# Reordering the two-batch lead-in: layer norm, residual, router and key-value steps of the first batches across all engines

A Trainium2 kernel in raw Bass, reviewed for correctness before it was run.

## The reference

~~~python
import numpy as np
import jax
import jax.numpy as jnp
def _softmax(x, axis=-1):
    return jax.nn.softmax(x, axis=axis)
def _gelu(x):
    return jax.nn.gelu(x, approximate=True)
def _silu(x):
    return jax.nn.silu(x)
def _sigmoid(x):
    return jax.nn.sigmoid(x)
def _layernorm(x, axis=-1, eps=1e-05):
    m = jnp.mean(x, axis=axis, keepdims=True)
    v = jnp.var(x, axis=axis, keepdims=True)
    return (x - m) / jnp.sqrt(v + eps)
def _scatter_add(tgt, idx, src, axis=0):
    return tgt.at[idx].add(src)
def _segment_sum(src, seg, n):
    return jax.ops.segment_sum(src, seg, n)
kernel_name = 'mk_hybrid_d1_jaxref_r8_0067f2'
def setup_inputs(seed: int=0):
    np.random.seed(seed)
    _w = jnp.asarray
    def _L0_attn_a_setup():
        import jax, jax.numpy as jnp
        import numpy as np
        FOCUS = 3
        EPS = 1e-06
        def _norm_last(t):
            return t / jnp.sum(t, axis=-1, keepdims=True)
        key = jax.random.key(seed)
        ks = jax.random.split(key, 6)
        B, N, C = (4, 512, 128)
        s = 0.02
        return {'x': jax.random.normal(ks[0], (B, N, C), jnp.float32), 'w_qkv': jax.random.normal(ks[1], (3 * C, C), jnp.float32) * s, 'w_proj': jax.random.normal(ks[2], (C, C), jnp.float32) * s, 'b_proj': jax.random.normal(ks[3], (C,), jnp.float32) * s, 'w_dwc': jax.random.normal(ks[4], (C, 3), jnp.float32) * s, 'b_dwc': jax.random.normal(ks[5], (C,), jnp.float32) * s}
    _L0_attn_a_in = _L0_attn_a_setup()
    def _L0_attn_b_setup():
        import jax, jax.numpy as jnp
        import numpy as np
        TAU_INV = 0.5
        V_TH = 1.0
        DECAY = 0.9
        ATAN_ALPHA = 2.0
        LN_EPS = 1e-05
        @jax.custom_vjp
        def spike(x):
            return (x >= 0.0).astype(x.dtype)
        def _spike_fwd(x):
            return (spike(x), x)
        def _spike_bwd(x, g):
            sg = ATAN_ALPHA * 0.5 / (1.0 + (jnp.pi * 0.5 * ATAN_ALPHA * x) ** 2)
            return (g * sg,)
        spike.defvjp(_spike_fwd, _spike_bwd)
        def lif_step(v, x_t):
            v = v + (x_t - v) * TAU_INV
            s = spike(v - V_TH)
            v = v * (1.0 - s)
            return (v, s)
        def lif_scan(x):
            xT = jnp.swapaxes(x, 0, 1)
            _, sT = jax.lax.scan(lif_step, jnp.zeros_like(xT[0]), xT)
            return jnp.swapaxes(sT, 0, 1)
        def layernorm(x, g, b):
            mu = jnp.mean(x, axis=-1, keepdims=True)
            var = jnp.mean((x - mu) ** 2, axis=-1, keepdims=True)
            return (x - mu) * jax.lax.rsqrt(var + LN_EPS) * g + b
        def srwkv_forward(x, Wr, Wk, Wv, Wo, W1, b1, W2, b2, ln1_g, ln1_b, ln2_g, ln2_b):
            residual = x
            R = jnp.einsum('btd,ed->bte', x, Wr)
            K = jnp.einsum('btd,ed->bte', x, Wk)
            V = jnp.einsum('btd,ed->bte', x, Wv)
            RT = jnp.swapaxes(R, 0, 1)
            KT = jnp.swapaxes(K, 0, 1)
            VT = jnp.swapaxes(V, 0, 1)
            B, _, D = x.shape
            z = jnp.zeros((B, D), dtype=x.dtype)
            def step(carry, inp):
                h, vr, vk, vv = carry
                r_in, k_in, v_in = inp
                vr, r = lif_step(vr, r_in)
                vk, k = lif_step(vk, k_in)
                vv, v = lif_step(vv, v_in)
                h = h * DECAY + k * v
                y = r * h
                return ((h, vr, vk, vv), y)
            _, yT = jax.lax.scan(step, (z, z, z, z), (RT, KT, VT))
            attn_out = jnp.einsum('tbd,ed->bte', yT, Wo)
            x1 = layernorm(residual + attn_out, ln1_g, ln1_b)
            h1 = jnp.einsum('btd,fd->btf', x1, W1) + b1
            s1 = lif_scan(h1)
            h2 = jnp.einsum('btf,df->btd', s1, W2) + b2
            ffn_out = lif_scan(h2)
            return layernorm(x1 + ffn_out, ln2_g, ln2_b)
        key = jax.random.key(seed)
        ks = jax.random.split(key, 8)
        B, T, D, F = (8, 128, 128, 512)
        s_d = 1.0 / np.sqrt(D)
        s_f = 1.0 / np.sqrt(F)
        return {'x': jax.random.normal(ks[0], (B, T, D), jnp.float32), 'Wr': jax.random.normal(ks[1], (D, D), jnp.float32) * s_d, 'Wk': jax.random.normal(ks[2], (D, D), jnp.float32) * s_d, 'Wv': jax.random.normal(ks[3], (D, D), jnp.float32) * s_d, 'Wo': jax.random.normal(ks[4], (D, D), jnp.float32) * s_d, 'W1': jax.random.normal(ks[5], (F, D), jnp.float32) * s_d, 'b1': jnp.zeros((F,), jnp.float32), 'W2': jax.random.normal(ks[6], (D, F), jnp.float32) * s_f, 'b2': jnp.zeros((D,), jnp.float32), 'ln1_g': jnp.ones((D,), jnp.float32), 'ln1_b': jnp.zeros((D,), jnp.float32), 'ln2_g': jnp.ones((D,), jnp.float32), 'ln2_b': jnp.zeros((D,), jnp.float32)}
    _L0_attn_b_in = _L0_attn_b_setup()
    def _L0_ffn_setup():
        import jax, jax.numpy as jnp
        import numpy as np
        DIM = 128
        HID = 256
        E = 8
        K = 2
        key = jax.random.key(seed)
        ks = jax.random.split(key, 5)
        s_in = 1.0 / np.sqrt(DIM)
        s_hid = 1.0 / np.sqrt(HID)
        x = jax.random.normal(ks[0], (2, 256, DIM), dtype=jnp.float32)
        Wg = jax.random.uniform(ks[1], (DIM, E), minval=-s_in, maxval=s_in, dtype=jnp.float32)
        W1 = jax.random.uniform(ks[2], (E, DIM, HID), minval=-s_in, maxval=s_in, dtype=jnp.float32)
        W3 = jax.random.uniform(ks[3], (E, DIM, HID), minval=-s_in, maxval=s_in, dtype=jnp.float32)
        W2 = jax.random.uniform(ks[4], (E, HID, DIM), minval=-s_hid, maxval=s_hid, dtype=jnp.float32)
        return {'x': x, 'Wg': Wg, 'W1': W1, 'W3': W3, 'W2': W2}
    _L0_ffn_in = _L0_ffn_setup()
    _d = {'L0_attn_a_x': _L0_attn_a_in['x'], 'L0_attn_a_w_qkv': _L0_attn_a_in['w_qkv'], 'L0_attn_a_w_proj': _L0_attn_a_in['w_proj'], 'L0_attn_a_b_proj': _L0_attn_a_in['b_proj'], 'L0_attn_a_w_dwc': _L0_attn_a_in['w_dwc'], 'L0_attn_a_b_dwc': _L0_attn_a_in['b_dwc'], 'L0_attn_b_Wr': _L0_attn_b_in['Wr'], 'L0_attn_b_Wk': _L0_attn_b_in['Wk'], 'L0_attn_b_Wv': _L0_attn_b_in['Wv'], 'L0_attn_b_Wo': _L0_attn_b_in['Wo'], 'L0_attn_b_W1': _L0_attn_b_in['W1'], 'L0_attn_b_b1': _L0_attn_b_in['b1'], 'L0_attn_b_W2': _L0_attn_b_in['W2'], 'L0_attn_b_b2': _L0_attn_b_in['b2'], 'L0_attn_b_ln1_g': _L0_attn_b_in['ln1_g'], 'L0_attn_b_ln1_b': _L0_attn_b_in['ln1_b'], 'L0_attn_b_ln2_g': _L0_attn_b_in['ln2_g'], 'L0_attn_b_ln2_b': _L0_attn_b_in['ln2_b'], 'L0_ffn_Wg': _L0_ffn_in['Wg'], 'L0_ffn_W1': _L0_ffn_in['W1'], 'L0_ffn_W3': _L0_ffn_in['W3'], 'L0_ffn_W2': _L0_ffn_in['W2']}
    _x0 = _d['L0_attn_a_x']
    _d['L0_attn_a_x'] = jax.random.normal(jax.random.fold_in(jax.random.key(seed), 1), (8, 512, 128), dtype=_x0.dtype)
    del _x0
    return _d
def reference(L0_attn_a_x, L0_attn_a_w_qkv, L0_attn_a_w_proj, L0_attn_a_b_proj, L0_attn_a_w_dwc, L0_attn_a_b_dwc, L0_attn_b_Wr, L0_attn_b_Wk, L0_attn_b_Wv, L0_attn_b_Wo, L0_attn_b_W1, L0_attn_b_b1, L0_attn_b_W2, L0_attn_b_b2, L0_attn_b_ln1_g, L0_attn_b_ln1_b, L0_attn_b_ln2_g, L0_attn_b_ln2_b, L0_ffn_Wg, L0_ffn_W1, L0_ffn_W3, L0_ffn_W2):
    def _L0_attn_a_ref(x, w_qkv, w_proj, b_proj, w_dwc, b_dwc):
        import jax, jax.numpy as jnp
        import numpy as np
        FOCUS = 3
        EPS = 1e-06
        def _norm_last(t):
            return t / jnp.sum(t, axis=-1, keepdims=True)
        B, N, C = x.shape
        H = 16
        d = C // H
        qkv = jnp.einsum('bnc,oc->bno', x, w_qkv).reshape(B, N, 3, H, d)
        qkv = jnp.transpose(qkv, (2, 0, 3, 1, 4))
        q, k, v = (qkv[0], qkv[1], qkv[2])
        q = _norm_last(jax.nn.relu(q) + EPS)
        k = _norm_last(jax.nn.relu(k) + EPS)
        q = _norm_last(q ** FOCUS)
        k = _norm_last(k ** FOCUS)
        kv = jnp.einsum('bhnd,bhne->bhde', k, v)
        z = 1.0 / (jnp.einsum('bhnd,bhd->bhn', q, k.sum(axis=2)) + EPS)
        out = jnp.einsum('bhnd,bhde,bhn->bhne', q, kv, z)
        out = jnp.transpose(out, (0, 2, 1, 3)).reshape(B, N, C)
        xp = jnp.pad(out, ((0, 0), (1, 1), (0, 0)))
        conv = xp[:, 0:N, :] * w_dwc[:, 0] + xp[:, 1:N + 1, :] * w_dwc[:, 1] + xp[:, 2:N + 2, :] * w_dwc[:, 2] + b_dwc
        out = out + conv
        return jnp.einsum('bnc,oc->bno', out, w_proj) + b_proj
    def _L0_attn_b_ref(x, Wr, Wk, Wv, Wo, W1, b1, W2, b2, ln1_g, ln1_b, ln2_g, ln2_b):
        import jax, jax.numpy as jnp
        import numpy as np
        TAU_INV = 0.5
        V_TH = 1.0
        DECAY = 0.9
        ATAN_ALPHA = 2.0
        LN_EPS = 1e-05
        @jax.custom_vjp
        def spike(x):
            return (x >= 0.0).astype(x.dtype)
        def _spike_fwd(x):
            return (spike(x), x)
        def _spike_bwd(x, g):
            sg = ATAN_ALPHA * 0.5 / (1.0 + (jnp.pi * 0.5 * ATAN_ALPHA * x) ** 2)
            return (g * sg,)
        spike.defvjp(_spike_fwd, _spike_bwd)
        def lif_step(v, x_t):
            v = v + (x_t - v) * TAU_INV
            s = spike(v - V_TH)
            v = v * (1.0 - s)
            return (v, s)
        def lif_scan(x):
            xT = jnp.swapaxes(x, 0, 1)
            _, sT = jax.lax.scan(lif_step, jnp.zeros_like(xT[0]), xT)
            return jnp.swapaxes(sT, 0, 1)
        def layernorm(x, g, b):
            mu = jnp.mean(x, axis=-1, keepdims=True)
            var = jnp.mean((x - mu) ** 2, axis=-1, keepdims=True)
            return (x - mu) * jax.lax.rsqrt(var + LN_EPS) * g + b
        def srwkv_forward(x, Wr, Wk, Wv, Wo, W1, b1, W2, b2, ln1_g, ln1_b, ln2_g, ln2_b):
            residual = x
            R = jnp.einsum('btd,ed->bte', x, Wr)
            K = jnp.einsum('btd,ed->bte', x, Wk)
            V = jnp.einsum('btd,ed->bte', x, Wv)
            RT = jnp.swapaxes(R, 0, 1)
            KT = jnp.swapaxes(K, 0, 1)
            VT = jnp.swapaxes(V, 0, 1)
            B, _, D = x.shape
            z = jnp.zeros((B, D), dtype=x.dtype)
            def step(carry, inp):
                h, vr, vk, vv = carry
                r_in, k_in, v_in = inp
                vr, r = lif_step(vr, r_in)
                vk, k = lif_step(vk, k_in)
                vv, v = lif_step(vv, v_in)
                h = h * DECAY + k * v
                y = r * h
                return ((h, vr, vk, vv), y)
            _, yT = jax.lax.scan(step, (z, z, z, z), (RT, KT, VT))
            attn_out = jnp.einsum('tbd,ed->bte', yT, Wo)
            x1 = layernorm(residual + attn_out, ln1_g, ln1_b)
            h1 = jnp.einsum('btd,fd->btf', x1, W1) + b1
            s1 = lif_scan(h1)
            h2 = jnp.einsum('btf,df->btd', s1, W2) + b2
            ffn_out = lif_scan(h2)
            return layernorm(x1 + ffn_out, ln2_g, ln2_b)
        return srwkv_forward(x, Wr, Wk, Wv, Wo, W1, b1, W2, b2, ln1_g, ln1_b, ln2_g, ln2_b)
    def _L0_ffn_ref(x, Wg, W1, W3, W2):
        import jax, jax.numpy as jnp
        import numpy as np
        DIM = 128
        HID = 256
        E = 8
        K = 2
        orig_shape = x.shape
        xt = x.reshape(-1, x.shape[-1])
        T = xt.shape[0]
        scores = xt @ Wg
        ew, ei = jax.lax.top_k(scores, K)
        ew = jax.nn.softmax(ew, axis=-1)
        combine = jnp.zeros((T, E), dtype=xt.dtype)
        combine = combine.at[jnp.arange(T)[:, None], ei].add(ew)
        out = jnp.zeros_like(xt)
        for e in range(E):
            h = jax.nn.silu(xt @ W1[e]) * (xt @ W3[e])
            out = out + combine[:, e:e + 1] * (h @ W2[e])
        return out.reshape(orig_shape)
    x = L0_attn_a_x
    x = x + _L0_attn_a_ref(_layernorm(x, axis=-1), L0_attn_a_w_qkv, L0_attn_a_w_proj, L0_attn_a_b_proj, L0_attn_a_w_dwc, L0_attn_a_b_dwc)
    x = x + _L0_ffn_ref(_layernorm(x, axis=-1), L0_ffn_Wg, L0_ffn_W1, L0_ffn_W3, L0_ffn_W2)
    x = x + _L0_attn_b_ref(_layernorm(x, axis=-1), L0_attn_b_Wr, L0_attn_b_Wk, L0_attn_b_Wv, L0_attn_b_Wo, L0_attn_b_W1, L0_attn_b_b1, L0_attn_b_W2, L0_attn_b_b2, L0_attn_b_ln1_g, L0_attn_b_ln1_b, L0_attn_b_ln2_g, L0_attn_b_ln2_b)
    x = x + _L0_ffn_ref(_layernorm(x, axis=-1), L0_ffn_Wg, L0_ffn_W1, L0_ffn_W3, L0_ffn_W2)
    return x
_drawn_inputs = setup_inputs
def setup_inputs(seed=0):
    import zlib
    import numpy as np
    out = dict(_drawn_inputs(seed))
    spreads = {'L0_attn_b_b1': (0.0, 0.1),
     'L0_attn_b_b2': (0.0, 0.1),
     'L0_attn_b_ln1_g': (1.0, 0.2),
     'L0_attn_b_ln1_b': (0.0, 0.1),
     'L0_attn_b_ln2_g': (1.0, 0.2),
     'L0_attn_b_ln2_b': (0.0, 0.1)}
    factors = {'L0_attn_a_w_qkv': 6.881,
     'L0_attn_a_w_proj': 5.187,
     'L0_attn_a_w_dwc': 8.0,
     'L0_attn_a_b_dwc': 8.0,
     'L0_attn_b_Wr': 8.0,
     'L0_attn_b_Wk': 8.0,
     'L0_attn_b_Wv': 8.0,
     'L0_attn_b_Wo': 8.0}
    for name, (base, spread) in spreads.items():
        noise = np.random.default_rng([zlib.crc32(name.encode()), seed]).standard_normal(out[name].shape)
        drawn = base * np.exp(spread * noise) if base else spread * noise
        out[name] = jnp.asarray(drawn.astype(out[name].dtype))
    for name, factor in factors.items():
        out[name] = (out[name] * factor).astype(out[name].dtype)
    return out
~~~

## The kernel before

This version passed the check below.

Parts that the change does not touch are left out, as marked.

~~~python
import concourse.bass as bass
from concourse import mybir
from contextlib import ExitStack
from collections import namedtuple
LayerNorm = namedtuple("LayerNorm", "stats mv var rstd has_var has_rstd")
Stages = namedtuple("Stages", "load hand ffn fin scan")
Unit = namedtuple("Unit", "no routed tiles place")
class Steps:
    def __init__(self, eng, sem):
        self.eng, self.sem, self.n, self.base = eng, sem, 0, 0
    def did(self, instruction):
        instruction.then_inc(self.sem, 1)
        self.n += 1
    def settle(self, wait=None):
        if wait:
            wait(self.eng, self.sem, self.base + self.n)
        else:
            self.eng.wait_ge(self.sem, self.base + self.n)
def rounds(eng, steps, start, end, body, each=0):
    before = steps.n
    with eng.Fori(start, end) as i:
        steps.base = (i - start) * each
# ... lines 23 to 25 left out
def peeled(eng, steps, start, end, body):
    before = steps.n
    body(start)
    rounds(eng, steps, start + 1, end, body, steps.n - before)
def is_first(i):
    return isinstance(i, int) and i == 0
def build_program(nc, dram):
# ... lines 33 to 36 left out
    ALU = mybir.AluOpType
    ACT = mybir.ActivationFunctionType
    AX = mybir.AxisListType.X
    x_in_dram, out_dram = dram["x"], dram["out"]
    B, N, C = x_in_dram.shape
    P = 128
    TILES = N // P
    E, _, HID = dram["W1"].shape
    CHUNKS = HID // P
    F = dram["lif_w1"].shape[1]
    FCH = F // P
    HEADS, HD = 16, 8
    TOP = 2
    LN_EPS, ATT_EPS = 1e-5, 1e-6
    V_TH, DECAY, HALF = 1.0, 0.9, 0.5
    STEPS = P // B
    SUBS = N // STEPS
    PER = 4
    COLS = (3 + FCH + 1) * B
    SCORES = slice(3 * P, 3 * P + TILES * E)
    CA, CB, CC = 0, 3 * B, (3 + FCH) * B
    LAG_C, LAG_G = 4, 5
    ctx = ExitStack()
    with ctx:
        def sb(name, shape, dt=fp32):
            return ctx.enter_context(nc.sbuf_tensor(name, shape, dt))
        def sem(name):
            return ctx.enter_context(nc.semaphore(name))
# ... lines 65 to 155 left out
        def bank(name):
            return ctx.enter_context(nc.psum_tensor(name, [P, 512], fp32))
        up_banks = [[bank("up_a1"), bank("up_a3")], [bank("up_b1"), bank("up_b3")]]
        down_bank = bank("down_bank")
        side0, side1, side2 = bank("side0"), bank("side1"), bank("side2")
        signals = """
            load_w load_c x_loaded zeros hi_split lo_split
            up_ready silu_done gated down_ready y_weighted sum_started added
            xT_ps hi_done lo_done router_ps scores_done lead_done tanh_done top_done comb_done
            xn_done xnT_ps xnT_done qkv_ps qkv_out qk_first cubed cubes_summed cubes_inverse qk_done kv_ps kv_masked qT_ps qT_done
            att_ps z_added z_inverse att_done conv_mid conv_done proj_ps xb_done res_done resn_done
            z_done x2_stored z_stored
            zT_ps zT_done rkv_ps in_a y_done wo_ps x1p_done x1n_done x1T_ps x1T_done lif1_ps in_b
# ... lines 169 to 173 left out
        x2_dram = nc.dram_tensor("x2_scratch", (B, N, C), fp32, kind="Internal").ap()
        z_dram = nc.dram_tensor("z_scratch", (B, N, C), fp32, kind="Internal").ap()
# ... lines 176 to 178 left out
        LOADS_W, LOADS_C = 11, 8
        GROUPS = SUBS // PER
# ... lines 181 to 185 left out
        ALL = range(TILES)
        HALVES = ALL[:TILES // 2], ALL[TILES // 2:]
        EARLY = [Unit(B - 2, B - 2, HALVES[0], 0), Unit(B - 1, B - 1, HALVES[0], 1)]
        LATE = [Unit(B, B - 2, HALVES[1], 0), Unit(B + 1, B - 1, HALVES[1], 1)]
        UNITS = B + len(LATE)
        LATE_ENDS = [PER * (k + 1) + 2 for k in range(len(LATE))]
# ... lines 192 to 199 left out
        def span(u):
            return slice(u.tiles[0] * P, (u.tiles[-1] + 1) * P)
        def part(t, u):
            return t[:, u.tiles[0]:u.tiles[-1] + 1]
        def first_half(lead_in, slot, end, expert, closing, rest, loop):
            for a, c in ((0, None), (1, 0)):
                for k in range(E):
                    slot(k, a, c)
                    if c == 0:
                        lead_in(k)
                end(a, c, lambda: None)
            def batch(b):
                known = isinstance(b, int)
                a = None if known and b + 2 >= B else b + 2
                c = None if known and b + 1 >= B else b + 1
                u = unit_of_batch(b)
                for e in range(E):
                    expert(u, e, lambda: slot(e, a, c))
                    rest(b, e)
                end(a, c, lambda: closing(u))
            batch(0)
            loop(1, B - 2, batch)
            batch(B - 2)
            batch(B - 1)
        def stages(t):
            if not isinstance(t, int):
                return Stages(load=True, hand=True, ffn=True, fin=True, scan=True)
            return Stages(load=t + 1 < SUBS, hand=0 <= t - 1 < SUBS, ffn=0 <= t - 3 < SUBS,
                           fin=0 <= t - LAG_G < SUBS, scan=0 <= t < SUBS + LAG_C)
        def upto(n):
            return min(n, SUBS) if isinstance(n, int) else n
        def expert_before(u, e):
            if e:
                return u, e - 1
            if isinstance(u.no, int) and u.no <= UNITS:
                return (LATE[u.no - B - 1], E - 1) if u.no > B else None
            return Unit(u.no - 1, u.routed - 1, ALL, 0), E - 1
        def spiking_block(sub, loop, experts, finish):
            sub(-1, PER - 1, -1, stages(-1), None, None)
            sub(0, 0, -1, stages(0), None, None)
            def unit(j):
                return LATE[j] if isinstance(j, int) and j < 2 else unit_of_group(j - 2)
            def group(j):
                known = isinstance(j, int)
                u = unit(j)
                for i in range(PER):
                    t = j * PER + 1 + i
                    coming = None if i < PER - 1 or (known and j == 0) else B - 1 + j
                    sub(t, (1 + i) % PER, j, stages(t), (u, 2 * i), coming)
            for j in range(3):
# ... lines 250 to 259 left out
        def _(sp):
# ... lines 261 to 267 left out
            def load_x(b):
                if not is_first(b):
                    sp.wait_ge(s.xn_done, b)
                    sp.wait_ge(s.xb_done, b)
# ... lines 272 to 308 left out
            def load_z(c, slot):
                if not isinstance(c, int) or c >= PER:
                    sp.wait_ge(s.x1p_done, c - PER + 1)
                sp.dma_start(tile(z_ring[:, slot]), by_time(z_dram, c)).then_inc(z_loaded[slot], 16)
            def load_x2(c, slot):
                if not isinstance(c, int) or c >= PER:
                    sp.wait_ge(s.x3_done, c - PER + 1)
                sp.dma_start(tile(x2_ring[:, slot]), by_time(x2_dram, c)).then_inc(x2_loaded[slot], 16)
# ... lines 317 to 347 left out
        def _(pe):
# ... lines 349 to 353 left out
            def up(u, e, chunks=range(CHUNKS)):
                if e == 0:
                    pe.wait_ge(s.lo_done, u.routed + 1)
                for c in chunks:
                    if not (is_first(u.no) and e == 0):
                        pe.wait_ge(s.gated, u.no * 2 * E + 2 * e + c - 1)
                    for k in range(2):
# ... lines 361 to 366 left out
            def down(u, e, half=None):
                tiles = u.tiles if half is None else split(u.tiles)[half]
                if not half:
                    pe.wait_ge(s.gated, u.no * 2 * E + 2 * e + 2)
                    if not (is_first(u.no) and e == 0):
                        pe.wait_ge(s.y_weighted, u.no * E + e)
                for j in tiles:
# ... lines 374 to 376 left out
                if half != 0:
                    last.then_inc(s.down_ready, 1)
            def router_in(m, bank):
                for j in range(TILES):
                    last = nc.tensor.transpose(bank[:, j * P:(j + 1) * P], resn[:, j], ident[:])
                last.then_inc(s.xT_ps, 1)
            def router(m):
                pe.wait_ge(s.lo_done, m + 1)
                for j in range(TILES):
# ... lines 386 to 389 left out
            def t_x(b):
                pe.wait_ge(s.xn_done, b + 1)
                if not is_first(b):
                    pe.wait_ge(s.z_added, b)
                for j in range(TILES):
                    last = nc.tensor.transpose(side0[:, j * P:(j + 1) * P], xn[:, j], ident[:])
                last.then_inc(s.xnT_ps, 1)
            def qkv(b, tiles):
                pe.wait_ge(s.xnT_done, b + 1)
                for j in tiles:
                    if j >= 2:
                        pe.wait_ge(s.qkv_out, b * TILES + j - 1)
                    elif j == 1 and not is_first(b):
                        pe.wait_ge(s.att_done, b)
                    mm((side1, side2)[j % 2][:, 0:3 * C], xnT[:, j * P:(j + 1) * P], qkv_w[:],
                       start=True, stop=True).then_inc(s.qkv_ps, 1)
            def kv(b):
                pe.wait_ge(s.qk_done, b + 1)
                for j in range(TILES):
                    k_tile = qk[:, j, HEADS:2 * HEADS].rearrange("p h d -> p (h d)")
                    last = mm(side0[:, 0:C + 1], k_tile, v_one[:, j], start=(j == 0), stop=(j == TILES - 1))
                last.then_inc(s.kv_ps, 1)
                if not is_first(b):
                    pe.wait_ge(s.res_done, b)
                for j in range(TILES):
# ... lines 415 to 417 left out
            def attend(b):
                pe.wait_ge(s.kv_masked, b + 1)
                pe.wait_ge(s.qT_done, b + 1)
                if not is_first(b):
                    pe.wait_ge(s.scores_done, b)
                mm(side0[:, 0:N], ks_m[:], qT[:], start=True, stop=True)
                mm(side2[:, 0:N], kv_m[:], qT[:], start=True, stop=True).then_inc(s.att_ps, 1)
            def project(b, following):
                pe.wait_ge(s.conv_done, b + 1)
                if following is not None:
                    pe.wait_ge(s.qkv_out, (following + 1) * TILES)
                for j in range(TILES):
                    last = mm(side1[:, j * C:(j + 1) * C], conv[:, j * P:(j + 1) * P], proj_w[:],
                              start=True, stop=True)
                last.then_inc(s.proj_ps, 1)
            def slot(k, a, c):
                if k == 0 and c is not None:
                    attend(c)
                if k == 1 and a is not None:
                    t_x(a)
                if k == 2 and a is not None:
                    qkv(a, (0, 1))
                if k == 3 and a is not None:
                    qkv(a, (2, 3))
                if k == 4 and c is not None:
                    project(c, a)
            def end(a, c, closing):
                if a is not None:
                    kv(a)
                if c is not None:
                    pe.wait_ge(s.resn_done, c + 1)
                    router_in(c, side2)
                closing()
                if c is not None:
                    if a is not None:
                        pe.wait_ge(s.kv_masked, a + 1)
                    router(c)
            def expert(u, e, beside):
                up(u, e)
                if e:
                    down(u, e - 1)
                beside()
            def lead_in(k):
                if k == 3:
                    pe.wait_ge(s.load_w, 16 * LOADS_W)
                if k == E - 1:
                    pe.wait_ge(s.lo_split, 2)
            def loop(start, last, batch):
                with pe.Fori(start, last) as b:
                    batch(b)
            pe.wait_ge(s.load_c, 16 * LOADS_C)
            first_half(lead_in, slot, end, expert, lambda u: down(u, E - 1), lambda b, e: None, loop)
# ... lines 470 to 480 left out
            def rkv(t, on, r):
# ... lines 482 to 484 left out
                if r is not None:
                    pe.wait_ge(s.scores_done, r + 1)
                for k in range(3):
                    last = mm(side0[:, k * P:(k + 1) * P], rkv_w[:, k], zT[:], start=True, stop=True)
# ... lines 489 to 497 left out
            def lif1(t, q, on):
                pe.wait_ge(s.x1T_done, t)
                if on.ffn:
                    pe.wait_ge(s.in_c, t - 2)
                elif t > 1:
                    pe.wait_ge(s.in_b, t - 1)
                for k in range(FCH):
                    last = mm(side2[:, k * P:(k + 1) * P], lif1_w[:, k * P:(k + 1) * P], x1T_ring[:, (q - 1) % PER],
                              start=True, stop=True)
                last.then_inc(s.lif1_ps, 1)
            def lif2(t):
# ... lines 509 to 514 left out
                for k in range(FCH):
                    for part in range(3):
                        last = mm(side2[:, 0:P], lif2_part[:, 2 - part, k], s1[:, k],
                                  start=(k == 0 and part == 0), stop=(k == FCH - 1 and part == 2))
                last.then_inc(s.lif2_ps, 1)
            def sub(t, q, j, on, experts, coming):
                if isinstance(t, int) and t < 0:
                    pe.wait_ge(s.scores_done, B)
                u, e = experts or (None, None)
                r = u.routed if e == 0 and not is_late(u) else None
                if experts:
# ... lines 526 to 534 left out
                if r is not None:
                    if on.load:
                        pe.wait_ge(s.zT_done, t + 2)
                    if on.fin:
                        pe.wait_ge(s.g_copied, t - LAG_G + 1)
                    router(r)
                if on.load:
                    rkv(t, on, r)
# ... lines 543 to 550 left out
                if coming is not None:
                    pe.wait_ge(s.x3n_done, (coming - B + 1) * PER)
                    pe.wait_ge(s.x1T_done, upto(t))
                    router_in(coming, side1)
                if on.hand:
                    lif1(t, q, on)
                if experts:
                    down(u, e, 1)
            def experts(u, e):
                up(u, e)
                down(*expert_before(u, e))
                if e == 0:
                    pe.wait_ge(s.in_a, SUBS)
                    pe.wait_ge(s.g_copied, SUBS)
                    router(u.routed)
            def loop(start, end, group):
                peeled(pe, Steps(pe, None), start, end, group)
            spiking_block(sub, loop, experts, lambda u: down(u, E - 1))
        @block.scalar
        def _(act):
            st = Steps(act, s.act_steps)
            activation = nc.scalar.activation
            def silus(u, e):
                for c in range(CHUNKS):
                    act.wait_ge(s.up_ready, u.no * 4 * E + 4 * e + 2 * c + 1)
                    if not (is_first(u.no) and e == 0):
                        act.wait_ge(s.gated, u.no * 2 * E + 2 * e + c - 1)
                    activation(silu[:, c, span(u)], up_banks[c][0][:, span(u)], ACT.Silu).then_inc(s.silu_done, 1)
            def copy_scores(m):
                act.wait_ge(s.router_ps, m + 1)
                if not is_first(m):
                    act.wait_ge(s.comb_done, m)
                activation(scores[:].rearrange("p j e -> p (j e)"), side0[:, SCORES], ACT.Copy)\
                 .then_inc(s.scores_done, 1)
            def start_sum(u, phase1):
                if phase1:
                    act.wait_ge(s.res_done, u.routed + 1)
                else:
                    act.wait_ge(s.x3_done, (u.routed - B + 1) * PER)
                if not is_first(u.no):
                    act.wait_ge(s.added, (u.no - 1) * E + 1)
                activation(first[:, u.place], res[:], ACT.Copy).then_inc(s.sum_started, 1)
            def weigh(u, e):
                act.wait_ge(s.down_ready, u.no * E + e + 1)
                if not (is_first(u.no) and e < 2):
                    act.wait_ge(s.added, u.no * E + e - 1)
                if e == 0:
# ... lines 598 to 601 left out
                last.then_inc(s.y_weighted, 1)
            def router_hi(m, bank):
                act.wait_ge(s.xT_ps, m + 1)
                activation(x_hi[:, place_of(m)], bank[:, 0:N], ACT.Copy).then_inc(s.hi_done, 1)
            def top_weights(m):
                act.wait_ge(s.lead_done, m + 1)
                activation(lead_tanh[:], lead[:], ACT.Tanh, scale=0.5).then_inc(s.tanh_done, 1)
                act.wait_ge(s.tanh_done, m + 1)
                for k in range(TOP):
# ... lines 611 to 615 left out
            def copy_qkv(b, tiles):
                if not is_first(b):
                    act.wait_ge(s.qT_ps, b)
                for j in tiles:
                    act.wait_ge(s.qkv_ps, b * TILES + j + 1)
                    ps = (side1, side2)[j % 2]
                    activation(qk[:, j].rearrange("p h d -> p (h d)"), ps[:, 0:2 * C], ACT.Relu)
                    activation(v_one[:, j, 0:C], ps[:, 2 * C:3 * C], ACT.Copy).then_inc(s.qkv_out, 1)
            def copy_qT(b):
                act.wait_ge(s.qT_ps, b + 1)
                activation(qT[:], side1[:, 0:N], ACT.Copy).then_inc(s.qT_done, 1)
            def conv_centre(b):
                act.wait_ge(s.att_done, b + 1)
                activation(conv[:], att[:, 1:N + 1], ACT.Identity, scale=centre_w[:, 0:1],
                           bias=cols[:, DWB:DWB + 1]).then_inc(s.conv_mid, 1)
            act.wait_ge(s.load_c, 16 * LOADS_C)
            activation(half_b1[:], cols[:, B1:B1 + FCH], ACT.Copy, scale=HALF)
            activation(half_b2[:], cols[:, B2:B2 + 1], ACT.Copy, scale=HALF)
            st.did(activation(centre_w[:], cols[:, DW + 1:DW + 2], ACT.Copy, bias=1.0))
            st.settle()
            def slot(k, a, c):
                if k == 1 and a is not None:
                    copy_xT(a)
                if k == 2 and a is not None:
                    copy_qkv(a, (0, 1))
                if k == 3 and a is not None:
                    copy_qkv(a, (2, 3))
            def end(a, c, closing):
                if a is not None:
                    copy_qT(a)
                if c is not None:
                    router_hi(c, side2)
                closing()
                if c is not None:
                    copy_scores(c)
            def expert(u, e, beside):
                silus(u, e)
                if e:
                    weigh(u, e - 1)
                else:
                    start_sum(u, True)
                if e == 2 and not (isinstance(u.no, int) and u.no + 1 >= B):
                    conv_centre(u.no + 1)
                if e == 0:
                    top_weights(u.routed)
                beside()
            def lead_in(k):
                if k == 1:
                    conv_centre(0)
                if k == 0:
                    act.wait_ge(s.load_w, 16 * LOADS_W)
                    activation(gate_hi[:], gate_f[:], ACT.Copy)
                    for e in range(E):
# ... lines 669 to 678 left out
            def sub(t, q, j, on, experts, coming):
                u, e = experts or (None, None)
                r = u.routed if e == 0 and not is_late(u) else None
                if experts:
# ... lines 683 to 694 left out
                if r is not None:
                    copy_scores(r)
                if on.load:
                    act.wait_ge(s.rkv_ps, t + 2)
# ... lines 699 to 701 left out
                if on.ffn:
                    act.wait_ge(s.lif2_ps, t - 2)
                    fill(t, q, CC, B, side2[:, 0:P], bias=half_b2[:, 0:1]).then_inc(s.in_c, 1)
                if on.hand:
                    act.wait_ge(s.x1T_ps, t)
# ... lines 707 to 710 left out
                if coming is not None:
                    router_hi(coming, side1)
                if on.hand:
                    act.wait_ge(s.lif1_ps, t)
                    for k in range(FCH):
                        last = fill(t, q, CB + k * B, B, side2[:, k * P:(k + 1) * P], bias=half_b1[:, k:k + 1])
                    last.then_inc(s.in_b, 1)
                if experts:
                    weigh(u, e)
            def experts(u, e):
                silus(u, e)
                weigh(*expert_before(u, e))
                if e == 0:
                    start_sum(u, False)
                    copy_scores(u.routed)
                    top_weights(u.routed)
            def spiking_loop(start, end, group):
# ... lines 728 to 730 left out
        def _(pool):
# ... lines 732 to 742 left out
            g.memset(h_decay[:, :, 0:1], 0.0).then_inc(s.zeros, 1)
            def rstd(ln, k):
                wait_apart(pool, ln.has_var, k + 1)
                st.did(g.tensor_scalar(ln.var[:], ln.mv[:, :, 1], LN_EPS, None, ALU.add))
                st.settle()
                n = ln.var.shape[1]
                g.tensor_tensor(ln.rstd[:], ln.var[:], minus_half[:, 0:n], ALU.pow).then_inc(ln.has_rstd, 1)
            def add(u, e, phase1):
                pool.wait_ge(s.y_weighted, u.no * E + e + 1)
                if e == 0:
                    pool.wait_ge(s.sum_started, u.routed + 1)
                if not (is_first(u.no) and e == 0):
                    pool.wait_ge(s.added, u.no * E + e)
                last = e == E - 1
                if last:
                    if phase1 or is_late(u) or (isinstance(u.no, int) and u.no == UNITS):
                        if not is_first(u.no):
                            pool.wait_ge(s.x2_stored, 16 * u.no)
                            pool.wait_ge(s.z_done, u.no)
                    else:
                        pool.wait_ge(s.out_stored, (u.no - UNITS) * 16 * PER)
                source = acc if e else first[:, u.place]
                g.tensor_tensor(part(moe_out if last else acc, u), part(source, u), part(weighted[:, e % 2], u),
                                ALU.add).then_inc(s.added, 1)
            def add_bias(b):
                pool.wait_ge(s.x_loaded, 16 * (b + 1))
                if not is_first(b):
                    pool.wait_ge(s.res_done, b)
                for j in range(TILES):
                    last = g.tensor_tensor(x_plus_b[:, j], x_tok[:, j], proj_b[:], ALU.add)
                last.then_inc(s.xb_done, 1)
            def in_lead(c):
                return c is None or is_first(c)
            def cube(b):
                pool.wait_ge(s.qk_first, b + 1)
                st.did(g.tensor_tensor(qk2[:], qk[:], qk[:], ALU.mult))
                st.settle()
                g.tensor_tensor(qk2[:], qk2[:], qk[:], ALU.mult).then_inc(s.cubed, 1)
            def slot(k, a, c):
                if k == 0 and a is not None:
                    if not (in_lead(c) and a == 1):
                        rstd(ln_x, a)
                    if in_lead(c) and a == 0:
                        add_bias(a)
                if k == 4 and a is not None:
                    if not in_lead(c):
                        cube(a)
                    elif a == 0:
                        rstd(ln_x, 1)
                if k == 5 and c is not None:
                    rstd(ln_r, c)
                if k == 6 and a is not None and not (in_lead(c) and a == 0):
                    add_bias(a)
            def expert(u, e, beside):
                if e:
                    add(u, e - 1, True)
                beside()
            def rest(b, e):
                if e == 0 and not is_first(b):
                    rstd(ln_z, b - 1)
            pool.wait_ge(s.load_c, 16 * LOADS_C)
            def lead_in(k):
                if k != 1:
                    return
                for e in range(E):
                    pool.wait_ge(s.hi_split, e + 1)
                    last = g.tensor_tensor(experts_lo[:, e], experts_f[:, e], experts_hi[:, e].bitcast(fp32),
                                           ALU.subtract)
                last.then_inc(s.lo_split, 1)
            first_half(lead_in, slot, lambda a, c, closing: closing(), expert,
                       lambda u: add(u, E - 1, True), rest,
                       lambda start, last, batch: rounds(pool, st, start, last, batch, 4))
            rstd(ln_z, B - 1)
            def sub(t, q, j, on, experts, coming):
                u, e = experts or (None, None)
                c = t - LAG_G
                if on.fin:
                    place = (q - LAG_G) % PER
                    rstd(ln_g, c)
                if on.hand:
                    rstd(ln_a, t - 1)
                if on.fin:
                    pool.wait_ge(s.g_normed, c + 1)
# ... lines 826 to 833 left out
                if on.fin:
                    rstd(ln_m, c)
                if experts and expert_before(u, e):
                    add(*expert_before(u, e), False)
                if experts:
                    add(u, e, False)
                if isinstance(t, int) and t in LATE_ENDS:
                    rstd(ln_z, B + LATE_ENDS.index(t))
            def spiking_loop(start, end, group):
                peeled(pool, st, start, end, group)
# ... lines 844 to 846 left out
        def _(dve):
# ... lines 848 to 874 left out
            def normalise(ln, k, dst, src, tiles, done):
                dve.wait_ge(ln.has_rstd, k + 1)
                for j in tiles:
                    ins = v.tensor_scalar(dst(j), src(j), ln.mv[:, j, 0:1], ln.rstd[:, j:j + 1],
                                          ALU.subtract, ALU.mult)
                ins.then_inc(done, 1)
            def router_lo(m, bank):
                dve.wait_ge(s.hi_done, m + 1)
                v.tensor_tensor(x_lo[:, place_of(m)], bank[:, 0:N], x_hi[:, place_of(m)].bitcast(fp32), ALU.subtract).then_inc(s.lo_done, 1)
            def route_steps(m):
                def find():
                    wait_apart(dve, s.scores_done, m + 1)
                    for j in range(TILES):
                        ins = v.max(best[:, j], scores[:, j])
                    st.did(ins)
                def compare():
                    st.settle()
                    v.tensor_tensor(lead[:], best[:, :, 0], best[:, :, 1], ALU.subtract).then_inc(s.lead_done, 1)
                    for j in range(TILES):
                        ins = v.max_index(best_no[:, j], best[:, j], scores[:, j])
# ... lines 895 to 915 left out
            def route(m):
                for step in route_steps(m):
                    step()
            def norm_x(b):
                dve.wait_ge(s.x_loaded, 16 * (b + 1))
                stats(ln_x, lambda j: x_tok[:, j], ALL)
            def norm_x2(b):
                if not is_first(b):
                    dve.wait_ge(s.xnT_ps, b)
                normalise(ln_x, b, lambda j: xn[:, j], lambda j: x_tok[:, j], ALL, s.xn_done)
            def merge(t):
                return t[:].rearrange("p j h d -> p (j h) d")
            def inv():
                return qk_inv[:].rearrange("p j h -> p (j h)").unsqueeze(2).to_broadcast([P, TILES * 2 * HEADS, HD])
            def qk_sums(b):
                dve.wait_ge(s.qkv_out, (b + 1) * TILES)
                flat = qk[:].rearrange("p j h d -> p (j h d)")
                st.did(v.tensor_scalar(flat, flat, ATT_EPS, None, ALU.add))
# ... lines 934 to 936 left out
                st.did(v.reciprocal(qk_inv[:], qk_sum[:]))
            def qk_norm(b):
                st.settle()
                v.tensor_tensor(merge(qk), merge(qk), inv(), ALU.mult).then_inc(s.qk_first, 1)
            def cube(b):
                dve.wait_ge(s.qk_first, b + 1)
                st.did(v.tensor_tensor(qk2[:], qk[:], qk[:], ALU.mult))
                st.settle()
                v.tensor_tensor(qk2[:], qk2[:], qk[:], ALU.mult).then_inc(s.cubed, 1)
            def cube_sums(b):
                dve.wait_ge(s.cubed, b + 1)
                st.did(v.tensor_reduce(qk_sum[:], qk2[:], axis=AX, op=ALU.add))
# ... lines 949 to 953 left out
            def mask_kv(b):
                dve.wait_ge(s.kv_ps, b + 1)
                if not is_first(b):
                    dve.wait_ge(s.att_ps, b)
                v.tensor_tensor(kv_m[:], side0[:, 0:C], head_mask[:], ALU.mult)
# ... lines 959 to 965 left out
            def attended(b):
                dve.wait_ge(s.z_inverse, b + 1)
                v.tensor_tensor(att[:, 1:N + 1], side2[:, 0:N], z_inv[:], ALU.mult).then_inc(s.att_done, 1)
            def conv_sides(b):
                dve.wait_ge(s.conv_mid, b + 1)
                st.did(v.scalar_tensor_tensor(conv[:], att[:, 0:N], cols[:, DW:DW + 1], conv[:], ALU.mult, ALU.add))
                st.settle()
                v.scalar_tensor_tensor(conv[:], att[:, 2:N + 2], cols[:, DW + 2:DW + 3], conv[:], ALU.mult, ALU.add)\
                 .then_inc(s.conv_done, 1)
            def residual(b):
                dve.wait_ge(s.proj_ps, b + 1)
                dve.wait_ge(s.xb_done, b + 1)
                if not is_first(b):
                    dve.wait_ge(s.sum_started, b)
                v.tensor_tensor(res[:].rearrange("p j c -> p (j c)"), side1[:, 0:N],
                                x_plus_b[:].rearrange("p j c -> p (j c)"), ALU.add).then_inc(s.res_done, 1)
                dve.wait_ge(s.res_done, b + 1)
                stats(ln_r, lambda j: res[:, j], ALL)
            def norm_res(b):
                if not is_first(b):
                    dve.wait_ge(s.xT_ps, b)
                normalise(ln_r, b, lambda j: resn[:, j], lambda j: res[:, j], ALL, s.resn_done)
            def norm_out_stats(u):
                dve.wait_ge(s.added, (u.no + 1) * E)
                stats(ln_z, lambda j: moe_out[:, j], u.tiles)
            def norm_out(u):
                if not is_first(u.no):
                    dve.wait_ge(s.z_stored, 16 * u.no)
                normalise(ln_z, u.no, lambda j: z_tok[:, j], lambda j: moe_out[:, j], u.tiles, s.z_done)
            def in_lead(c):
                return c is None or is_first(c)
            def slot(k, a, c):
                if k == 0:
                    if c is not None:
                        add_to_z(c)
                    if a is not None and not (in_lead(c) and a == 1):
                        norm_x(a)
                if k == 1:
                    if is_first(a):
                        norm_x2(a)
                    if c is not None:
                        invert_z(c)
                if k == 2 and c is not None:
                    attended(c)
                if k == 3:
                    if c is not None:
                        conv_sides(c)
                    if a is not None:
                        qk_sums(a)
                if k == 4 and a is not None:
                    qk_norm(a)
                    if in_lead(c):
                        cube(a)
                        if a == 0:
                            norm_x(1)
                if k == 5 and is_first(a):
                    norm_x2(1)
                if k == 5 and c is not None:
                    residual(c)
                if k == 6:
                    if a is not None:
                        cube_sums(a)
                    if c is not None:
                        norm_res(c)
                if k == 7 and a is not None and in_lead(c):
                    cube_norm(a)
            def end(a, c, closing):
                if a is not None:
                    mask_kv(a)
                if c is not None:
                    router_lo(c, side2)
                closing()
            def expert(u, e, beside):
                if not (isinstance(u.no, int) and u.no + 2 >= B):
                    if e == 1:
                        norm_x2(u.no + 2)
                    if e == E - 1:
                        cube_norm(u.no + 2)
                gate_products(u, e)
                if e == 0:
                    route(u.routed)
                beside()
            def rest(b, e):
                if not is_first(b):
                    if e == 0:
                        norm_out_stats(unit_of_batch(b - 1))
                    if e == 2:
                        norm_out(unit_of_batch(b - 1))
            def lead_in(k):
                if k != 5:
                    return
                dve.wait_ge(s.hi_split, E)
                v.tensor_tensor(gate_lo[:], gate_f[:], gate_hi[:].bitcast(fp32), ALU.subtract)\
                 .then_inc(s.lo_split, 1)
# ... lines 1060 to 1076 left out
            def sub(t, q, j, on, experts, coming):
# ... lines 1078 to 1080 left out
                source = lif_in[:, q % 2]
                u, e = experts or (None, None)
                def carry_in():
                    v.tensor_copy(kv_in[:, :, 0:1], h_out[:, :, STEPS:STEPS + 1])
# ... lines 1085 to 1214 left out
def kernel(**inputs):
# ... lines 1216 to 1223 left out
    arrays = {
# ... lines 1225 to 1245 left out
        "expert_no": np.tile(np.arange(8, dtype=np.float32), (128, 1)),
# ... lines 1247 to 1250 left out
    for name, value in arrays.items():
        dram[name] = nc.dram_tensor(f"in_{name}", value.shape, mybir.dt.from_np(value.dtype),
                                    kind="ExternalInput").ap()
        feeds[f"in_{name}"] = value
    dram["out"] = nc.dram_tensor("out_x", arrays["x"].shape, mybir.dt.float32, kind="ExternalOutput").ap()
# ... lines 1256 to 1259 left out
~~~

## The change

The change shortens the pipeline fill before the first expert runs. In the second lead-in pass it brings batch 0's residual, its normalisation and the low part of its router input forward. PE then routes batch 0 before it builds batch 1's key-value product, so routing no longer waits for the end of the cube chain. Batch 1's layer-norm statistics move to the end of the first pass, and one shared `in_lead(a, c)` replaces the per-engine helpers. The steady loop keeps its order.

~~~diff
--- before.py
+++ after.py
@@ -220,8 +220,10 @@
             batch(0)
             loop(1, B - 2, batch)
             batch(B - 2)
             batch(B - 1)
+        def in_lead(a, c):
+            return a is not None and (c is None or is_first(c))
         def stages(t):
             if not isinstance(t, int):
                 return Stages(load=True, hand=True, ffn=True, fin=True, scan=True)
             return Stages(load=t + 1 < SUBS, hand=0 <= t - 1 < SUBS, ffn=0 <= t - 3 < SUBS,
@@ -441,8 +443,16 @@
                     qkv(a, (2, 3))
                 if k == 4 and c is not None:
                     project(c, a)
             def end(a, c, closing):
+                if in_lead(a, c) and c is not None:
+                    pe.wait_ge(s.resn_done, c + 1)
+                    pe.wait_ge(s.qkv_out, (a + 1) * TILES)
+                    router_in(c, side2)
+                    router(c)
+                    pe.wait_ge(s.scores_done, c + 1)
+                    kv(a)
+                    return
                 if a is not None:
                     kv(a)
                 if c is not None:
                     pe.wait_ge(s.resn_done, c + 1)
@@ -640,8 +650,13 @@
                     copy_qkv(a, (0, 1))
                 if k == 3 and a is not None:
                     copy_qkv(a, (2, 3))
             def end(a, c, closing):
+                if in_lead(a, c) and c is not None:
+                    router_hi(c, side2)
+                    copy_scores(c)
+                    copy_qT(a)
+                    return
                 if a is not None:
                     copy_qT(a)
                 if c is not None:
                     router_hi(c, side2)
@@ -770,29 +785,27 @@
                     pool.wait_ge(s.res_done, b)
                 for j in range(TILES):
                     last = g.tensor_tensor(x_plus_b[:, j], x_tok[:, j], proj_b[:], ALU.add)
                 last.then_inc(s.xb_done, 1)
-            def in_lead(c):
-                return c is None or is_first(c)
             def cube(b):
                 pool.wait_ge(s.qk_first, b + 1)
                 st.did(g.tensor_tensor(qk2[:], qk[:], qk[:], ALU.mult))
                 st.settle()
                 g.tensor_tensor(qk2[:], qk2[:], qk[:], ALU.mult).then_inc(s.cubed, 1)
             def slot(k, a, c):
                 if k == 0 and a is not None:
-                    if not (in_lead(c) and a == 1):
+                    if not in_lead(a, c) or c is None:
                         rstd(ln_x, a)
-                    if in_lead(c) and a == 0:
+                    if is_first(a):
                         add_bias(a)
                 if k == 4 and a is not None:
-                    if not in_lead(c):
+                    if not in_lead(a, c):
                         cube(a)
-                    elif a == 0:
-                        rstd(ln_x, 1)
                 if k == 5 and c is not None:
                     rstd(ln_r, c)
-                if k == 6 and a is not None and not (in_lead(c) and a == 0):
+                if k == 7 and is_first(a):
+                    rstd(ln_x, 1)
+                if k == 6 and a is not None and not is_first(a):
                     add_bias(a)
             def expert(u, e, beside):
                 if e:
                     add(u, e - 1, True)
@@ -991,15 +1004,16 @@
             def norm_out(u):
                 if not is_first(u.no):
                     dve.wait_ge(s.z_stored, 16 * u.no)
                 normalise(ln_z, u.no, lambda j: z_tok[:, j], lambda j: moe_out[:, j], u.tiles, s.z_done)
-            def in_lead(c):
-                return c is None or is_first(c)
             def slot(k, a, c):
+                lead = in_lead(a, c)
                 if k == 0:
+                    if lead and c is not None:
+                        norm_x2(a)
                     if c is not None:
                         add_to_z(c)
-                    if a is not None and not (in_lead(c) and a == 1):
+                    if a is not None and not (lead and c is not None):
                         norm_x(a)
                 if k == 1:
                     if is_first(a):
                         norm_x2(a)
@@ -1011,29 +1025,40 @@
                     if c is not None:
                         conv_sides(c)
                     if a is not None:
                         qk_sums(a)
+                if lead:
+                    lead_slot(k, a, c)
+                    return
                 if k == 4 and a is not None:
                     qk_norm(a)
-                    if in_lead(c):
-                        cube(a)
-                        if a == 0:
-                            norm_x(1)
-                if k == 5 and is_first(a):
-                    norm_x2(1)
                 if k == 5 and c is not None:
                     residual(c)
                 if k == 6:
                     if a is not None:
                         cube_sums(a)
                     if c is not None:
                         norm_res(c)
-                if k == 7 and a is not None and in_lead(c):
+            def lead_slot(k, a, c):
+                if k == 4:
+                    if c is not None:
+                        residual(c)
+                    qk_norm(a)
+                    if c is not None:
+                        norm_res(c)
+                    cube(a)
+                    if c is not None:
+                        router_lo(c, side2)
+                if k == 6:
+                    cube_sums(a)
+                if k == 7:
                     cube_norm(a)
+                    if is_first(a):
+                        norm_x(1)
             def end(a, c, closing):
                 if a is not None:
                     mask_kv(a)
-                if c is not None:
+                if c is not None and not in_lead(a, c):
                     router_lo(c, side2)
                 closing()
             def expert(u, e, beside):
                 if not (isinstance(u.no, int) and u.no + 2 >= B):
~~~

## The check

The check is the build for the chip, then a run in the instruction-level simulator with its race detector on. The run must end, and the outputs must be finite and agree with the reference within bounds. The ways it can end:

A. it passes
B. a data race: two accesses to the same memory (SBUF, PSUM or DRAM) that nothing orders, a PSUM bank conflict among them
C. a semaphore race: a wait that different increments can meet, or an increment or clear that is not ordered with a wait and can change what the wait sees
D. deadlock or hang: instructions wait on each other for ever, whether the build finds the cycle, the simulator stops, or the run times out
E. NaN or inf turns up in an output or on the way
F. wrong values: finite, but they differ from the reference by more than the check allows
G. a read of memory that was never written or still holds another tile's data, or an access out of bounds
H. the build refuses the kernel: no space, an operand or instruction that the hardware rules do not allow, or a check of the builder such as low-precision accumulation
I. the chip stops the program with an error

## The review, before the run

**Scope.** `in_lead(a, c)` is true only for (0, None) and (1, 0). `batch(0)` has c = 1, the loop has a symbolic c, and the last two batches have a = None. The new branches therefore run only in the lead-in. Pool still makes four `did` calls per loop trip (`rstd` for ln_x, ln_r and ln_z, plus `cube`), which matches the 4 passed to `rounds`.

**Pass (0, None).**
- DVE runs `norm_x(0)`, `norm_x2(0)`, `qk_sums`, `qk_norm`, `cube`, `cube_sums`, `cube_norm`, `norm_x(1)`, `mask_kv(0)`.
- `norm_x(1)` needs `x_loaded` 32. The load for batch 1 waits for `xn_done` 1 and `xb_done` 1, and both are produced earlier.
- Pool's `rstd(ln_x, 1)` at k = 7 has its `has_var` 2 from that `norm_x(1)`. Safe.

**Pass (1, 0), buffers.**
- `norm_x2(1)` rewrites `xn` after `xnT_ps` 1. Safe.
- side1: `project(0, 1)` waits for `qkv_out` 8, and the q transposes in `kv(1)` wait for `res_done` 1. Safe.
- side2: `router_in(0, side2)` now follows `pe.wait_ge(s.qkv_out, (a + 1) * TILES)`, which is 8, so ACT has finished reading the last qkv tile. Safe.
- side0: the scores sit in columns 384 to 415 and `kv(1)` writes columns 0 to 128 of the same bank. `pe.wait_ge(s.scores_done, c + 1)` keeps PE off the bank while ACT reads it. Safe.
- `norm_res(0)` at k = 4 waits for Pool's `rstd(ln_r, 0)` at k = 5. Pool needs nothing from DVE beyond `residual(0)`, which DVE issues first. No cycle there.
- Skipping `closing()` is harmless, because it is `lambda: None` in the lead-in.

**The doubtful place: `router_lo(c, side2)` inside `lead_slot` at k = 4, against the unchanged `lead_in` functions.** `first_half` calls `slot(k, a, c)` and then `lead_in(k)` for each k, and calls `end` after k = 7. The queues are in order, so a wait blocks everything behind it on its engine.

1. DVE at slot 4 reaches `router_lo(0, side2)`, whose first line is `dve.wait_ge(s.hi_done, m + 1)`. It needs `hi_done` ≥ 1.
2. `hi_done` comes from ACT's `router_hi(0, side2)`, at the start of its `end(1, 0)`. That call starts with `act.wait_ge(s.xT_ps, m + 1)`.
3. `xT_ps` comes from PE's `router_in(0, side2)`, inside PE's `end(1, 0)`.
4. Before `end`, PE runs `lead_in(7)`: `if k == E - 1: pe.wait_ge(s.lo_split, 2)`.
5. `lo_split` has two visible increments. Pool's `experts_lo` subtraction gives 1. The other is DVE's `gate_lo` subtraction in `lead_in`, guarded by `if k != 5: return`.
6. DVE's `lead_in(5)` stands behind slot 4 in DVE's own stream, where DVE is blocked in step 1.

With numbers: `lo_split` stays at 1, PE wants 2, `xT_ps` stays at 0, `hi_done` stays at 0, and DVE never reaches `gate_lo`. The cycle is DVE → ACT → PE → DVE, and no other engine can break it.

The old code called `router_lo(0)` from DVE's `end`, after `lead_in(5)` had supplied the second `lo_split`, so the same PE wait was satisfied. Moving `router_lo` ahead of k = 5 without moving the `gate_lo` split or the PE wait closes the loop. A third increment of `lo_split` in the lines not shown could break it. That is unlikely, since the wait for 2 matches exactly the Pool and DVE increments.

**Earlier failures.** Everything before this point is ordered by the waits listed above. No arithmetic, operand shape or allocation changes, so a race, a bad value or a build refusal ahead of the stall is improbable. The program uses hand-written semaphores, so the stall should show up when the simulator can make no progress.

Chances: A 3%, B 1.5%, C 1%, D 92%, E 0.5%, F 1%, G 0.5%, H 0.3%, I 0.2%.

Forecast: D.

## The result

The version deadlocked.

~~~text
DeadlockException: Deadlock detected!
simulate(): machine quiescent with 22 timeline(s) still parked — deadlock:
  core 0 I-11694: parked on DeviceAcquire { device: Engine { engine: Activation, component: WAIT_STAGE }, role: OTHER, parts: DeviceParts { mask: 65535, mode: 0 } }
  core 0 I-4002: parked on SemWait { wait: SyncWait { sync_type: semaphore, id: 125, ant_name: Some("xT_ps"), wait_mode: sem_ge_imm, wait_value: Some(1), wait_reg: None }, receive_overhead_ns: 8 }
  core 0 I-4004: parked on DeviceAcquire { device: Engine { engine: Activation, component: WAIT_STAGE }, role: OTHER, parts: DeviceParts { mask: 65535, mode: 0 } }
  core 0 I-4006: parked on DeviceAcquire { device: Engine { engine: Activation, component: WAIT_STAGE }, role: OTHER, parts: DeviceParts { mask: 65535, mode: 0 } }
  core 0 I-4008: parked on DeviceAcquire { device: Engine { engine: Activation, component: WAIT_STAGE }, role: OTHER, parts: DeviceParts { mask: 65535, mode: 0 } }
  core 0 I-4010: parked on DeviceAcquire { device: Engine { engine: Activation, component: WAIT_STAGE }, role: OTHER, parts: DeviceParts { mask: 65535, mode: 0 } }
  core 0 I-4012: parked on DeviceAcquire { device: Engine { engine: Activation, component: WAIT_STAGE }, role: OTHER, parts: DeviceParts { mask: 65535, mode: 0 } }
  core 0 I-4014: parked on DeviceAcquire { device: Engine { engine: Activation, component: WAIT_STAGE }, role: OTHER, parts: DeviceParts { mask: 65535, mode: 0 } }
  core 0 I-4016: parked on DeviceAcquire { device: Engine { engine: Activation, component: WAIT_STAGE }, role: OTHER, parts: DeviceParts { mask: 65535, mode: 0 } }
  core 0 I-418: parked on SemWait { wait: SyncWait { sync_type: semaphore, id: 117, ant_name: Some("lo_split"), wait_mode: sem_ge_imm, wait_value: Some(2), wait_reg: None }, receive_overhead_ns: 12 }
  core 0 I-6092: parked on SemWait { wait: SyncWait { sync_type: semaphore, id: 100, ant_name: Some("ln_x_has_var"), wait_mode: sem_ge_imm, wait_value: Some(3), wait_reg: None }, receive_overhead_ns: 35 }
  core 0 I-6094: parked on DeviceAcquire { device: Engine { engine: Pool, component: WAIT_STAGE }, role: OTHER, parts: DeviceParts { mask: 65535, mode: 0 } }
  core 0 I-6096: parked on DeviceAcquire { device: Engine { engine: Pool, component: WAIT_STAGE }, role: OTHER, parts: DeviceParts { mask: 65535, mode: 0 } }
  core 0 I-7211: parked on SemWait { wait: SyncWait { sync_type: semaphore, id: 126, ant_name: Some("hi_done"), wait_mode: sem_ge_imm, wait_value: Some(1), wait_reg: None }, receive_overhead_ns: 7 }
[cut]
~~~

## The repair

A later version passed the same check. Against the failing version:

~~~diff
--- before.py
+++ after.py
@@ -1071,19 +1071,19 @@
                     route(u.routed)
                 beside()
             def rest(b, e):
                 if not is_first(b):
                     if e == 0:
                         norm_out_stats(unit_of_batch(b - 1))
                     if e == 2:
                         norm_out(unit_of_batch(b - 1))
             def lead_in(k):
-                if k != 5:
+                if k != 3:
                     return
                 dve.wait_ge(s.hi_split, E)
                 v.tensor_tensor(gate_lo[:], gate_f[:], gate_hi[:].bitcast(fp32), ALU.subtract)\
                  .then_inc(s.lo_split, 1)
             def split_lif2():
                 st.did(v.tensor_copy(lif2_part[:, 0], lif2_f[:]))
                 st.settle()
                 st.did(v.tensor_tensor(lif2_rest[:], lif2_f[:], lif2_part[:, 0], ALU.subtract))
                 st.settle()
~~~

## Why

**The three positions in code order.** All three lie in the second lead-in pass, (a, c) = (1, 0). There `first_half` calls `slot(k, a, c)` and then `lead_in(k)` for each k, with `end` after k = 7.

- DVE: slot 4 ends with `router_lo(c, side2)`, which begins with `dve.wait_ge(s.hi_done, m + 1)`. Behind it in the same stream stands `lead_in(5)`, which computes `gate_lo` and gives an increment of `lo_split`.
- PE: `lead_in(7)` runs `pe.wait_ge(s.lo_split, 2)`. Behind it stands `end(1, 0)` with `router_in(c, side2)`, which increments `xT_ps`.
- ACT: `end(1, 0)` opens with `router_hi(c, side2)`. It waits for `xT_ps` and then increments `hi_done`.

So DVE waits for ACT, ACT for PE, and PE for DVE. Each increment needed stands behind the wait of the engine that must give it.

**The message against the code.** The tool shows `hi_done` ≥ 1, `xT_ps` ≥ 1 and `lo_split` ≥ 2. With m = 0 the first two are `router_lo(0)` and `router_hi(0)`. The only wait shown for `lo_split` at 2 is PE's `lead_in(7)`.

The fourth wait, `ln_x_has_var` ≥ 3, is `rstd(ln_x, 2)` in Pool's slot 0 of `batch(0)`, where a = 2. Its `norm_x(2)` lies beyond the point where DVE is stuck, so Pool is a victim. Pool being there also shows that it passed its own `lead_in(1)`. All eight `hi_split` increments had therefore arrived, and Pool had issued its one `lo_split` increment. What was missing was the increment from DVE. The entries on `WAIT_STAGE` wait for an engine's wait stage and not for a semaphore.

**What the change did.** Before it, DVE called `router_lo(0)` from `end`, after `lead_in(5)`. The change moved the call to slot 4, ahead of k = 5, and left both the `gate_lo` split and PE's wait where they were.

**The repair.** Its only changed line is `if k != 3:` in DVE's `lead_in`. The split now follows slot 3 and precedes slot 4, so DVE gives its `lo_split` before it can block on `hi_done`. PE passes `lead_in(7)` and issues `router_in(0)`. ACT then gives `hi_done`, and `router_lo(0)` goes on.

The earlier place adds no new cycle. `dve.wait_ge(s.hi_split, E)` is kept. ACT begins that split in `lead_in(0)`. In the code shown, the work ACT has before the end of the pass needs nothing from DVE, directly or through PE, later than `attended(0)` in DVE's slot 2: `conv_centre(0)` and the copies of batch 1's q, k and v need `att_done`, and `copy_xT(1)` needs `norm_x2(1)` and `add_to_z(0)` from slot 0.

This cures the order; it does not silence the check. No wait was dropped, and the repaired version passed, value comparison included.

The shared `in_lead`, the Pool reordering, `norm_x(1)` at slot 7, and the new PE and ACT branches in `end` stand unchanged in the passing version. Those branches belong to the cycle's path but needed no edit.

Moving PE's `lo_split` wait down to just before `router(c)` should break the cycle too (not run).

**Not settled.** The tool's list is cut: 14 of 22 parked entries are shown. Lines 669 to 678, which hold the rest of ACT's `lead_in`, are left out. Neither affects the cycle above.

## On a chip

A chip would hang as well: the waits are ordinary semaphore waits in the program, and nothing outside the three engines gives the missing increments. This rests on the code and on the Trainium skill's page "Debugging Trainium Hangs", which names an unsatisfiable set of semaphore waits as a cause of kernel hangs; an execute that outlives its timeout returns `NRT_TIMEOUT` or status 1204. It was not run on a chip.

## The review in hindsight

The review was right, with the right cycle and letter. The deciding step was to interleave `lead_in(k)` with `slot(k, a, c)` rather than read the changed functions alone: "DVE's `lead_in(5)` stands behind slot 4 in DVE's own stream, where DVE is blocked in step 1." The unchanged guard `if k != 5: return` and PE's unchanged `if k == E - 1` supplied the two edges that the diff does not show.

Counting the visible increments of `lo_split`, one from Pool and one from DVE, against the wait for 2 turned this from a suspicion into a closed cycle. Three of the four semaphore waits shown by the tool, `hi_done` 1, `xT_ps` 1 and `lo_split` 2, are the three the review predicted; the fourth is Pool's, a victim. It also named moving the `gate_lo` split as one of two ways out, which is what the repair does.

The review allowed for a hidden third increment of `lo_split`; PE parked at 2 shows that none arrived in time. No real flaw stands out.

## What to carry to other kernels

When a step with a wait is moved earlier in one engine's stream, list every increment that the engine used to give between the new place and the old one, and check whether any other engine needs one of them before it can satisfy the moved wait. Include unchanged callbacks that run between the moved steps, such as a `lead_in(k)` called after each slot, since the closing edge may lie outside the diff. One way to break such a cycle is to move the producer ahead of the wait and keep its own wait, as the passing version did, after checking that this wait can be met at the new place.
